# A change to a kernel

A Trainium2 kernel in raw Bass. Each change is traced through the code before it is run; then its result is given, and at the end why.

## The inputs

From the reference program:

~~~python
kernel_name = 'mk_seq_preln_d1_jaxref_r8_7ce3b1'
~~~

The reference program's inputs, by name, type and shape:

~~~text
L0_attn_x: float32 [4, 1024, 128]
L0_attn_Wqkv: float32 [128, 384]
L0_attn_Wout: float32 [128, 128]
L0_ffn_group_centroids: float32 [8, 128]
L0_ffn_expert_centroids: float32 [32, 128]
L0_ffn_bias: float32 [32]
L0_ffn_wg: float32 [32, 128, 256]
L0_ffn_wu: float32 [32, 128, 256]
L0_ffn_wd: float32 [32, 256, 128]
L0_ffn_sg: float32 [128, 256]
L0_ffn_su: float32 [128, 256]
L0_ffn_sd: float32 [256, 128]
~~~

## The kernel

This version passes the check below. Parts that the changes do not touch are left out, as marked.

~~~python
from collections import namedtuple
from contextlib import ExitStack
import concourse.bass as bass
from concourse import mybir
F32 = mybir.dt.float32
F32R = mybir.dt.float32r
BF16 = mybir.dt.bfloat16
U32 = mybir.dt.uint32
ALU = mybir.AluOpType
ACT = mybir.ActivationFunctionType
AX = mybir.AxisListType
P = 128
H, DH, WIN = 16, 8, 64
# ... lines 14 to 21 left out
PW = 2 * P
NX = 4
NU = PW // P * H // 4
NEG = -1e30
NE, NGR, TOPG, TOPK = 32, 8, 4, 4
EPG = NE // NGR
FF = 256
EPS = 1e-5
Tile = namedtuple("Tile", "n half b")
def tile_of(half, b):
    return Tile(2 * half + b, half, b)
def constants(N, T):
    import numpy as np
    cap = max(1, int(N / NE * TOPK * 1.25))
# ... lines 36 to 45 left out
    fields = {
# ... lines 47 to 56 left out
        "pair": ((p[:, None, None] * (N // P) + np.arange(N // P)[None, :, None]) * TOPK + np.arange(TOPK)).reshape(P, -1),
# ... lines 58 to 60 left out
    at, where = 0, {}
# ... lines 62 to 65 left out
def block_kernel(nc, x, w_qkv, w_out, group_c, expert_c, bias, w_g, w_u, w_d, s_g, s_u, s_d, const, out, where, cap):
    BT, T, D = x.shape
    N = BT * T
    NT = N // P
    NP = N // PW
    NSLOT = NE * cap
    ST = cap // P
    ROW = D + 2
    OOB = float(1 << 20)
# ... lines 75 to 81 stand in the diff
    def group_of(n):
        return [g for g, (first, last) in enumerate(GROUPS) if first <= 2 * n < last][0]
    NB = 3
    NZERO = 8
    FILL_ROWS = (0, 52, 103, P)
    NFILL = 4
    assert all(n * ST >= PW * k for k, n in enumerate(FILL_ROWS[:3])) and cap <= 3 * PW
    assert D == P and cap % P == 0 and NT % 2 == 0 and H * DH == D and T % PW == 0 and T // PW == NX
# ... lines 90 to 92 left out
    pairs_d = nc.dram_tensor("pair_results", [N * TOPK, D], F32, kind="Internal").ap()
    q_d = nc.dram_tensor("rotated_queries", [NP, NPART, DH, NS, NG * PW], BF16, kind="Internal").ap()
    k_d = nc.dram_tensor("rotated_keys", [NP, NPART, DH, NS, NG * (WIN + PW)], BF16, kind="Internal").ap()
    slots_v = slots_d.rearrange("(e p j) c -> e p (j c)", p=P, j=ST)
    pairs_v = pairs_d.rearrange("(p t k) d -> t p (k d)", p=P, k=TOPK)
    with ExitStack() as ctx:
# ... lines 99 to 103 left out
        bank = [bank_pairs[i // 2][:, i % 2] for i in range(8)]
        x_all = sb("x_all", [P, NT, D])
        xT_all = sb("xT_all", [P, WIN + N])
        xfT_all = xT_all[:, WIN:WIN + N]
# ... lines 108 to 114 left out
        wqkv = sb("wqkv", [P, 3 * D])
        wp = sb("wp", [P, 2, D])
        wsw = sb("wsw", [P, 2, D])
        wout = sb("wout", [P, D])
# ... lines 119 to 125 left out
        cent = sb("cent", [NGR + NE, D])
        cent_sq = sb("cent_sq", [NGR + NE, D])
# ... lines 128 to 132 left out
        st1 = sb("st1", [P, NT, 6])
        st2 = sb("st2", [P, 2, 6])
        mv1 = sb("mv1", [P, NT, 2])
        mv2 = sb("mv2", [P, 2, 2, 2])
        ve1 = sb("ve1", [P, NT])
        pn = sb("pn", [P, NT])
        off1 = sb("off1", [P, NT])
# ... lines 140 to 143 left out
        xn = sb("xn", [P, 2, D])
# ... lines 145 to 154 left out
        on = sb("on", [P, 2, D])
# ... lines 156 to 177 left out
        sgw = sb("sgw", [P, FF])
        suw = sb("suw", [P, FF])
        sdw = sb("sdw", [P, 2, D])
        wgu = sb("wgu", [P, 2, 2, FF])
        wdn = sb("wdn", [P, 2, 2, D])
        fill = sb("fill", [P, ST, ROW])
        zero = sb("zero", [P, TOPK * D])
        xg = sb("xg", [P, 2, ST, ROW])
        ypair = sb("ypair", [P, 2, ST, 2])
        yidx = sb("yidx", [P, 2, ST], U32)
        with ExitStack() as attention_only:
            qS = sb("qS", [P, NX, NG, PW], BF16, attention_only)
            kS = sb("kS", [P, NX, NG, WIN + PW], BF16, attention_only)
            pt = sb("pt", [P, NU, 512], F32, attention_only)
# ... lines 192 to 195 left out
        sact = sb("sact", [P, 2, 2, 512])
        yout = sb("yout", [P, 2, ST, D])
        rload = sb("rload", [P, NR, TOPK, D])
        results = [rload[:, 2 * c:2 * c + 2] for c in range(NR // 2)]
        names = """const_loaded tab_loaded x_first x_next x_loaded wqkv_loaded attn_w_loaded w_loaded cent_loaded fill_done zero_done
        zeroed cent_sum cent_len cent_unit centT_done centT_evac casts pick_cast fills swapped strip_fill strip_pen key_lead
        st1_done mv1_done ve1_ready n_pow off1_ready xn_ready xnT_done xnT_evac proj_done rope_c rope_s rope_sum split_hi split_rest split_mid split_lo
        qk_written v_done v_evac v_prev vals_zero p1_scores p1_reduced negm mT_done mT_evac
        p2_scores exp_done pv_done pv_evac pvT_done recip onorm oT_done oT_evac wout_done x1_ready ln2 powers_set w_pow off2_ready unit_ready xf_ready xf_copied
        xfT_done xfT_evac router_done sc_ready route gate_exp gate_done sel_ready acc_ready pos_done
        pos_read slots slot_ready sh_gu sh_act sh_mul sh_down sh_added
        xgT_done xgT_hi xgT_lo wgu_hi wgu_lo gu_done h_act h_mul down_done y_evac ypair_ready yidx_ready half_sum comb_step stored""".split()
        S = namedtuple("Semaphores", names)(*[sem(n) for n in names])
# ... lines 209 to 216 left out
        def wait(eng, s, value):
            if not (isinstance(value, int) and value < 1):
                eng.wait_ge(s, value)
        def hold(eng):
            eng.nop(nofuse=True)
        def attention_steps(step):
            for tau in range(-1, NP + 6):
                step(*[tau - k if 0 <= tau - k < NP else None for k in (-1, 0, 2, 3, 4, 5, 6)])
        def lagged_steps(eng, step, count, ahead):
            FIRST = 3
            LAST = FIRST + (count - 1 - FIRST) // 2 * 2
            lags = range(-1 if ahead else 0, 2)
            def straight(n):
                step(*[tile_of((n - k) // 2, (n - k) % 2) if 0 <= n - k < count else None for k in lags])
            for n in range(-1 if ahead else 0, FIRST):
                straight(n)
            with eng.Fori(0, (LAST - FIRST) // 2) as i:
                for c in range(2):
# ... lines 235 to 244 stand in the diff
            sp.dma_start(x_all[:, 0:4, :], x_v[:, 0:4, :]).then_inc(S.x_first, 16)
            sp.dma_start(cst[:, :], const[:, 0:TAB]).then_inc(S.const_loaded, 16)
            sp.dma_start(x_all[:, 4:12, :], x_v[:, 4:12, :]).then_inc(S.x_next, 16)
            sp.dma_start(tabs[:, :, :], const[:, TAB:TAB + 2 * T].rearrange("p (w t) -> p w t", w=2))\
              .then_inc(S.tab_loaded, 16)
            sp.wait_ge(S.wqkv_loaded, 16)
            sp.dma_start(x_all[:, 12:NT, :], x_v[:, 12:NT, :]).then_inc(S.x_loaded, 16)
            def load_wgu(e, c):
# ... lines 253 to 258 left out
            def zero_pairs():
                per = NT // NZERO
                for i in range(NZERO):
                    sp.dma_start(pairs_d.rearrange("(p t k) d -> p t (k d)", p=P, k=TOPK)[:, i * per:(i + 1) * per],
                                 zero[:, :].unsqueeze(1).broadcast_to([P, per, TOPK * D])).then_inc(S.zeroed, 16)
            def fill_slots(part, first, last):
                per = NE // NFILL
                lo, hi = FILL_ROWS[part:part + 2]
                for i in range(first, last):
                    sp.dma_start(slots_v[i * per:(i + 1) * per, lo:hi].rearrange("e p c -> p e c"),
                                 fill[lo:hi, :, :].rearrange("p j c -> p (j c)").unsqueeze(1)
                                 .broadcast_to([hi - lo, per, ST * ROW])).then_inc(filled[part], 16)
            def write_part(m, a):
                for w, (to, (first, step, count), lead) in enumerate(((q_d, Q_SLOTS[a], WIN), (k_d, K_SLOTS[a], 0))):
                    if w and a == 0:
                        sp.wait_ge(S.key_lead, m + 1)
                    rows = to[m, first:first + step * (count - 1) + 1:step].rearrange("n d s (g t) -> (d s g) n t", g=NG)
# ... lines 276 to 280 left out
            for m in range(NP):
# ... lines 282 to 287 left out
                wait(sp, S.p2_scores, NU * (m - NX + 1))
# ... lines 289 to 299 left out
                if m == NX:
                    sp.dma_start(sgw[:, :], s_g).then_inc(S.w_loaded, 16)
                    sp.dma_start(suw[:, :], s_u).then_inc(S.w_loaded, 16)
                    sp.dma_start(sdw[:, :, :], s_d.rearrange("(c p) n -> p c n", c=2)).then_inc(S.w_loaded, 16)
# ... lines 304 to 308 left out
            for b in range(NB):
                sp.wait_ge(dispatched[b], 16 * 2 * TOPK * len(range(b, NP, NB)))
# ... lines 311 to 329 left out
            for b in range(2):
                sp.wait_ge(y_sent[b], 16 * ST * (NE // 2))
# ... lines 332 to 339 left out
            for q in range(NR // 2, NT // 2):
# ... lines 341 to 343 left out
        def _(pool):
# ... lines 345 to 349 left out
            g.memset(fill[:, :, 0:D], 0.0).then_inc(S.fill_done, 1)
            g.memset(fill[:, :, D:D + 1], OOB).then_inc(S.fill_done, 1)
            g.memset(fill[:, :, D + 1:ROW], 0.0).then_inc(S.fill_done, 1)
# ... lines 353 to 370 left out
            def step(n, f, p, s, w, r, z):
                y = z - 1 if z is not None and 0 < z and z - 1 + 4 < NP else None
                def dispatch(m, j, k):
                    g.indirect_dma_start(
                        out=slots_d, out_offset=bass.IndirectOffsetOnAxis(ap=sidx[:, m % NB, j, k:k + 1], axis=0),
                        in_=xfe[:, m % NB, j, k, :], in_offset=None, bounds_check=NSLOT - 1,
                        oob_is_err=False).then_inc(dispatched[m % NB], 16)
                def paced(maxima_done):
                    if p is not None:
                        pool.wait_ge(S.p1_reduced, NU * p + maxima_done)
# ... lines 381 to 428 left out
            attention_steps(step)
            pool.wait_ge(S.zeroed, 16 * NZERO)
            def scatter(e, c, more):
                pool.wait_ge(S.yidx_ready, e + 1)
                for j in range(ST):
                    if j == 3 and more:
                        pool.wait_ge(S.h_mul, 4 * e + 8)
                    pool.wait_ge(S.y_evac, ST * e + (j + 1))
                    hold(pool)
                    g.indirect_dma_start(
                        out=pairs_d, out_offset=bass.IndirectOffsetOnAxis(ap=yidx[:, c, j:j + 1], axis=0),
                        in_=yout[:, c, j, :], in_offset=None, bounds_check=N * TOPK - 1,
# ... lines 441 to 447 left out
        def _(act):
            a = nc.scalar
            act.dma_start(wqkv[:, :], w_qkv).then_inc(S.wqkv_loaded, 16)
            act.dma_start(cent[0:NGR, :], group_c).then_inc(S.cent_loaded, 16)
            act.dma_start(cent[NGR:NGR + NE, :], expert_c).then_inc(S.cent_loaded, 16)
            act.dma_start(wout[:, :], w_out).then_inc(S.attn_w_loaded, 16)
            act.dma_start(bias_b[:, :], bias.rearrange("(o e) -> o e", o=1).broadcast_to([P, NE]))\
               .then_inc(S.attn_w_loaded, 16)
            act.wait_ge(S.cent_loaded, 32)
            a.activation(cent_sq[:, :], cent[:, :], ACT.Square, accum_out=cent_n[:, 0:1]).then_inc(S.cent_sum, 1)
# ... lines 458 to 463 stand in the diff
                        wait(act, S.pv_done, 2 * (s - 1) + (j + 1))
                        for st in range(NS):
                            u = 4 * j + NS * c + st
                            act.wait_ge(S.p2_scores, NU * s + (u + 1))
                            a.activation(pt[:, u], bank[2 + st][:, :], ACT.Exp, scale=QK_SCALE).then_inc(S.exp_done, 1)
                def values_out(m, j):
                    if m is not None:
                        act.wait_ge(S.pv_done, 2 * m + (j + 1))
                        wait(act, S.pvT_done, 2 * m - 1 + j)
                        a.copy(pvT[:, j], bank[6][:, :]).then_inc(S.pv_evac, 1)
# ... lines 474 to 481 left out
                if n is not None:
                    act.wait_ge(S.off1_ready, group_of(n) + 1)
                    wait(act, S.xnT_done, n)
                    for t in (2 * n, 2 * n + 1):
                        a.activation(xn[:, t % 2], x_all[:, t, :], ACT.Identity, bias=off1[:, t:t + 1], scale=pn[:, t:t + 1])\
                         .then_inc(S.xn_ready, 1)
                exponentials(0, 0)
                if r is not None:
                    act.wait_ge(S.off2_ready, r + 1)
                    wait(act, dispatched[r % NB], 16 * 2 * TOPK * (r // NB))
                    for j in range(2):
                        a.activation(xfe[:, r % NB, j, :, 0:D], x_all[:, 2 * r + j:2 * r + j + 1, :].broadcast_to([P, TOPK, D]),
                                     ACT.Identity, bias=off2[:, j:j + 1], scale=pout[:, r % 2, 0, j:j + 1])\
                         .then_inc(S.xf_ready, 1)
                if z is not None:
                    act.wait_ge(S.route, 16 * z + 15)
                    wait(act, S.gate_done, 2 * z)
# ... lines 499 to 504 stand in the diff
                if f is not None:
                    lead = parts[:, f % 2, :, 1, 0:WIN]
                    wait(act, S.qk_written, 16 * 6 * (f - 1))
                    if f % NX:
                        act.wait_ge(S.split_lo, f)
                        a.copy(lead, parts[:, 1 - f % 2, :, 1, PW:]).then_inc(S.key_lead, 1)
                    else:
                        a.copy(lead, field("zero").unsqueeze(2).broadcast_to([P, 3, WIN])).then_inc(S.key_lead, 1)
                    act.wait_ge(S.rope_sum, f + 1)
                    wait(act, S.qk_written, 16 * 6 * (f - 1))
                    a.copy(parts[:, f % 2, 0, :, WIN:], rr[:, :, :]).then_inc(S.split_hi, 1)
                if s is None:
                    middle()
                if r is not None:
                    a.copy(xfe[:, r % NB, :, :, D:D + 1],
                           pair[:, 2 * TOPK * r:2 * TOPK * (r + 1)].rearrange("p (j k o) -> p j k o", j=2, o=1))\
                     .then_inc(S.xf_copied, 1)
                values_out(s, 0)
# ... lines 523 to 528 stand in the diff
                    if p == 0:
                        act.wait_ge(S.vals_zero, 1)
                        act.wait_ge(S.fills, 3)
                    wait(act, S.pv_done, 2 * (p - 1))
                    new = bank[4][:, 0:PW].rearrange("p (j h d) -> p j h d", j=2, h=H)
                    b = p % 2
                    a.copy(vals[:, b, :, 1, :, 0:DH], new).then_inc(S.v_evac, 1)
                    a.copy(vals[WIN:P, b, :, 0, :, 0:DH], new[0:WIN]).then_inc(S.v_evac, 1)
# ... lines 537 to 539 left out
                        a.copy(vals[0:WIN, b, 0, 0, :, 0:DH], vals[WIN:P, 1 - b, 1, 1, :, 0:DH]).then_inc(S.v_prev, 1)
                if s is not None:
                    middle()
                if f == 1:
                    a.copy(pick[:, :, :], field("head_rows").unsqueeze(2).broadcast_to([P, NG, P])).then_inc(S.pick_cast, 1)
                exponentials(1, 1)
                if p is not None:
                    act.wait_ge(S.mT_done, p + 1)
# ... lines 548 to 560 stand in the diff
                        act.wait_ge(S.gu_done, 8 * e.n + (4 * ch + 2 * h + 1))
                        a.activation(hact[:, e.b, h, ch * CH:(ch + 1) * CH], bank[2 + h][:, 0:CH], ACT.Silu)\
                         .then_inc(S.h_act, 1)
                if en is not None:
                    act.wait_ge(wgu_arrived[en.b], 32 * (en.half + 1))
                    wait(act, S.gu_done, 8 * (en.n - 1))
                    a.copy(wgu_parts[:, en.b, 0], wgu[:, en.b]).then_inc(S.wgu_hi, 1)
                if e is not None:
                    wait(act, S.down_done, e.n - 1)
                    silu(0)
                if ed is not None:
                    act.wait_ge(S.down_done, ed.n + 1)
                    wait(act, y_sent[ed.b], 16 * ST * ed.half)
                    act.wait_ge(S.ypair_ready, ed.n + 1)
                    hold(act)
                    for j in range(ST):
                        a.activation(yout[:, ed.b, j], bank[6 + j // 4][:, j % 4 * D:(j % 4 + 1) * D], ACT.Copy,
                                     scale=ypair[:, ed.b, j, 1:2]).then_inc(S.y_evac, 1)
# ... lines 579 to 585 stand in the diff
            act.wait_ge(S.stored, 16 * NT // 2)
        @block.tensor
        def _(pe):
# ... lines 589 to 594 stand in the diff
                    if u == 0:
                        pe.wait_ge(S.casts, 6)
                        pe.wait_ge(S.centT_evac, 1)
                        pe.wait_ge(S.strip_fill, 2)
                        pe.wait_ge(S.strip_pen, 1)
                    if u == NU * p:
                        pe.wait_ge(strips[p % NX], 16 * 2 * NS * (p // NX + 1))
                    wait(pe, S.p1_reduced, u)
                    for st in range(NS):
                        rows = slice(STRIP * st, STRIP * (st + 1))
                        for hb in range(2):
                            mm(bank[st][hb * WIN:(hb + 1) * WIN, :].rearrange("p (c j) -> p c j", c=4),
                               ident_b[rows, rows], maskq_b[rows, :].unsqueeze(1).broadcast_to([STRIP, 4, P]),
                               start=True, stop=False, skip_group_check=True)
                    for i in range(4):
                        for st in range(NS):
                            rows = slice(STRIP * st, STRIP * (st + 1))
                            for hb in range(2):
                                at = j * P + hb * WIN
                                last = mm(bank[st][hb * WIN:(hb + 1) * WIN, i * P:(i + 1) * P],
# ... lines 615 to 619 left out
                def second_scores(j, c):
                    u = NU * s + 4 * j + NS * c
# ... lines 622 to 625 left out
                    if u == NU * s:
                        pe.wait_ge(S.mT_evac, s + 1)
                    wait(pe, S.exp_done, u)
                    for st in range(NS):
                        rows = slice(STRIP * st, STRIP * (st + 1))
                        mm(bank[2 + st][:, :].rearrange("p (c j) -> p c j", c=4), maskq_b[rows, :],
                           eye2_b[rows, :].unsqueeze(1).broadcast_to([STRIP, 4, P]),
                           start=True, stop=False, skip_group_check=True)
                    for i in range(4):
                        for st in range(NS):
                            rows = slice(STRIP * st, STRIP * (st + 1))
                            mm(bank[2 + st][:, i * P:(i + 1) * P], pick[rows, 4 * c + i, :], mT[rows, j * P:(j + 1) * P],
                               start=False, stop=False, skip_group_check=True)
                    for i in range(4):
                        for hb in range(2):
                            for st in range(NS):
                                rows = slice(STRIP * st, STRIP * (st + 1))
                                at = j * P + hb * WIN
                                last = mm(bank[2 + st][:, i * P + hb * WIN:i * P + (hb + 1) * WIN],
# ... lines 645 to 649 left out
                def weighted_values(m, j, c):
                    pe.wait_ge(S.exp_done, NU * m + 4 * j + NS * (c + 1))
                    if c == 0:
                        wait(pe, S.pv_evac, 2 * m + j)
                        wait(pe, S.onorm, m)
                    for i in range(0, 4, 2):
                        for hb in range(2):
                            for ii in (i, i + 1):
                                for st in range(NS):
# ... lines 659 to 661 left out
                                    last = mm(bank[6][32 * (h % 4):32 * (h % 4 + 1), to:to + WIN],
# ... lines 663 to 674 left out
                def projection_swapped():
# ... lines 676 to 678 left out
                    for c in range(2):
                        last = mm(bank[5][:, c * PW:(c + 1) * PW], wsw[:, c], xT_all[:, WIN + f * PW:WIN + (f + 1) * PW],
                                  start=True, stop=True)
                    last.then_inc(S.proj_done, 1)
                def projection():
# ... lines 684 to 688 left out
                    for c in range(2):
                        last = mm(bank[4][:, c * PW:(c + 1) * PW], wp[:, c], xT_all[:, WIN + f * PW:WIN + (f + 1) * PW],
# ... lines 691 to 708 left out
                if w is not None:
                    pe.wait_ge(S.pv_evac, 2 * w + 2)
                    pe.wait_ge(S.mT_evac, min(w + 2, NP))
                    wait(pe, S.x1_ready, w)
# ... lines 713 to 717 left out
                if z is not None:
                    pe.wait_ge(S.sel_ready, z + 1)
                    wait(pe, S.acc_ready, z)
                    pe.wait_ge(S.v_evac, 3 * min(z + 4, NP))
                    both = bank[4][:, 0:2 * NE].rearrange("p (j e) -> p j e", j=2)
                    m = marks[:, z % 2]
                    mm(both, before_b[:, :], m[:, 1:3], start=True, stop=False, skip_group_check=True)
                    mm(both, ones_b[:, :], m[:, 0:1].broadcast_to([P, 2, NE]), start=False, stop=False,
# ... lines 726 to 731 stand in the diff
                    first_scores(0, 1)
                if f is not None and s is not None:
                    projection()
                if s is not None:
                    second_scores(0, 1)
                if w is not None:
                    pe.wait_ge(S.onorm, w + 1)
                    for j in range(2):
# ... lines 740 to 748 left out
                if w is not None:
                    pe.wait_ge(S.oT_evac, w + 1)
                    for j in range(2):
                        last = mm(bank[7][:, PW + j * D:PW + (j + 1) * D], oT[:, j * P:(j + 1) * P], wout[:, :],
                                  start=True, stop=True)
                    last.then_inc(S.wout_done, 1)
                if r is not None:
# ... lines 756 to 760 left out
                    for j in range(2):
                        last = nc.tensor.transpose(bank[5][:, j * P:(j + 1) * P], xfe[:, r % NB, j, 0, 0:D], ident)
# ... lines 763 to 765 left out
                if p is not None:
# ... lines 767 to 771 left out
                    for j in range(2):
                        at = WIN + p * PW + j * P
                        last = mm(bank[4][:, j * D:(j + 1) * D], xT_all[:, at:at + P], wqkv[:, 2 * D:3 * D],
                                  start=True, stop=True)
                    last.then_inc(S.v_done, 1)
                if p is not None:
                    first_scores(1, 1)
                if r is not None:
                    pe.wait_ge(S.xfT_evac, r + 1)
                    for j in range(2):
                        at = PW + j * (NGR + NE)
# ... lines 783 to 788 stand in the diff
                if p is not None:
                    pe.wait_ge(S.negm, 2 * p + 2)
                    if w is not None:
                        pe.wait_ge(S.x1_ready, w + 1)
                    for j in range(2):
                        last = nc.tensor.transpose(bank[7][:, :].bitcast(BF16)[:, j * P:(j + 1) * P],
# ... lines 795 to 827 stand in the diff
                        for w in range(2):
                            wait(pe, (S.h_act, S.h_mul)[w],
                                 4 * e.n + (2 * ch + h - 1) if not isinstance(e.n, int) or e.n else 2 * ch + h - 1)
                            for wp, xp in ((0, 0), (0, 1), (1, 0)):
                                last = mm(bank[2 + 2 * w + h][:, 0:CH],
                                          wgu_parts[:, e.b, wp, w, h * P:(h + 1) * P],
                                          xgT_parts[:, e.b, xp, ch * CH:(ch + 1) * CH],
                                          start=(wp + xp == 0), stop=(wp == 1))
                            last.then_inc(S.gu_done, 1)
                if en is not None:
                    pe.wait_ge(xg_arrived[en.b], 16 * (en.half + 1))
                    wait(pe, S.xgT_lo, 2 * en.n)
                    for j in range(ST):
                        tt = nc.tensor.transpose(bank[j // 4][:, j % 4 * P:(j % 4 + 1) * P], xg[:, en.b, j, 0:D],
                                                 ident[:, :])
                        if j == 3 or j == ST - 1:
# ... lines 844 to 849 left out
                if ed is not None:
                    pe.wait_ge(wdn_arrived[ed.b], 16 * (ed.half + 1))
                    pe.wait_ge(S.h_mul, 4 * ed.n + 4)
                    wait(pe, S.y_evac, ST * ed.n)
                    for j in range(ST):
                        for h in range(2):
                            last = mm(bank[6 + j // 4][:, j % 4 * D:(j % 4 + 1) * D],
                                      hact[:, ed.b, h, j * P:(j + 1) * P], wdn[:, ed.b, h, :],
                                      start=(h == 0), stop=(h == 1))
                    last.then_inc(S.down_done, 1)
                if e is not None:
                    gate_up(1)
# ... lines 862 to 868 stand in the diff
            v.memset(ones_b[:, :], 1.0).then_inc(S.casts, 1)
            dve.wait_ge(S.wqkv_loaded, 16)
            for w in range(2):
                given = wqkv[:, w * D:(w + 1) * D].rearrange("p (g s c i) -> p c i s g", s=NS, c=2, i=HALF)
                into = wsw[:, w].rearrange("p (c i s g) -> p c i s g", c=2, i=HALF, s=NS)
                for c in range(2):
                    v.tensor_copy(into[:, c], given[:, 1 - c]).then_inc(S.swapped, 1)
                v.tensor_copy(wp[:, w].rearrange("p (d s g) -> p d s g", s=NS, g=NG),
                              wqkv[:, w * D:(w + 1) * D].rearrange("p (g s d) -> p d s g", s=NS, d=DH))\
                 .then_inc(S.swapped, 1)
            def statistics(first, last):
                for t in range(first, last):
                    v.bn_stats(st1[:, t], x_all[:, t, :]).then_inc(S.st1_done, 1)
# ... lines 882 to 885 left out
            def variances(group):
                first, last = GROUPS[group]
                dve.wait_ge(S.mv1_done, last)
                v.tensor_scalar(ve1[:, first:last], mv1[:, first:last, 1], EPS, None, ALU.add).then_inc(S.ve1_ready, 1)
            def offsets(group):
                first, last = GROUPS[group]
                dve.wait_ge(S.n_pow, group + 1)
                v.scalar_tensor_tensor(off1[:, first:last], mv1[:, first:last, 0], -1.0, pn[:, first:last], ALU.mult, ALU.mult)\
                 .then_inc(S.off1_ready, 1)
            dve.wait_ge(S.x_first, 16)
            for g in range(2):
                statistics(*GROUPS[g])
# ... lines 898 to 903 stand in the diff
                by_head = lambda bk: bk[:, :].rearrange("p (h d) -> p h d", h=H)
                def maxima(j, c):
                    dve.wait_ge(S.p1_scores, NU * p + 4 * j + NS * (c + 1))
                    v.tensor_reduce(mx[:, j, :, 4 * c:4 * c + 4], bank_pairs[0][:, :, :].rearrange("p s (c j) -> p s c j", c=4),
                                    AX.X, ALU.max).then_inc(S.p1_reduced, NS)
                top = mx[:, :, :, :].rearrange("p j s g -> p (j s) g")
                minus_part = lambda part: mp[:, :, :, part * NG:(part + 1) * NG].rearrange("p j s g -> p (j s) g")
                def minus():
                    dve.wait_ge(S.p1_reduced, NU * (p + 1))
# ... lines 913 to 915 left out
                    v.tensor_scalar(minus_part(0), top, -1.0, None, ALU.mult).then_inc(S.negm, 1)
                    dve.wait_ge(S.negm, 2 * p + 1)
                    v.scalar_tensor_tensor(minus_part(1), top, -1.0, minus_part(0), ALU.mult,
                                           ALU.subtract).then_inc(S.negm, 1)
                def rotate():
# ... lines 921 to 930 left out
                    for q, (t, bk, done) in ((1, (tb, bank[5], S.rope_s)), (0, (ta, bank[4], S.rope_c))):
                        dve.wait_ge(S.proj_done, 2 * f + 2 - q)
                        v.tensor_tensor(t[:, :, :], bk[:, :].rearrange("p (c t) -> p c t", c=2),
                                        tabs[:, q:q + 1, at:at + PW].broadcast_to([P, 2, PW]), ALU.mult).then_inc(done, 1)
# ... lines 935 to 939 left out
                    v.tensor_tensor(rr[:, :, :], ta[:, :, :], tb[:, :, :], ALU.add).then_inc(S.rope_sum, 1)
# ... lines 941 to 950 left out
                def low():
# ... lines 952 to 954 left out
                def normalise():
# ... lines 956 to 960 left out
                    v.tensor_tensor(on[:, :, :].rearrange("p j (h d) -> p j h d", h=H), sums[:, :, :, 0:DH],
                                    rec[:, :, :].unsqueeze(3).broadcast_to([P, 2, H, DH]), ALU.mult).then_inc(S.onorm, 1)
                def add_attention():
                    dve.wait_ge(S.wout_done, w + 1)
                    xs = x_all[:, 2 * w:2 * w + 2, :]
                    v.tensor_tensor(xs, xs, bank[7][:, PW:2 * PW].rearrange("p (j d) -> p j d", j=2), ALU.add)\
                     .then_inc(S.x1_ready, 1)
                def second_stats():
                    dve.wait_ge(S.x1_ready, w + 1)
# ... lines 970 to 976 left out
                def lengths():
# ... lines 978 to 980 left out
                    v.tensor_scalar(pin[:, 0:2], var.unsqueeze(1).broadcast_to([P, 2, 2]), EPS, None, ALU.add).then_inc(S.ln2, 1)
                    v.tensor_scalar(pin[:, 2], var, float(D), 1e-24 * EPS, ALU.mult, ALU.max).then_inc(S.ln2, 1)
                def second_norm():
                    dve.wait_ge(S.w_pow, r + 1)
                    wait(dve, S.xf_ready, 2 * r)
                    v.scalar_tensor_tensor(off2[:, :], mv2[:, r % 2, :, 0], -1.0, pout[:, r % 2, 0], ALU.mult, ALU.mult)\
                     .then_inc(S.off2_ready, 1)
                    v.tensor_tensor(unit[:, :], pout[:, r % 2, 1], pout[:, r % 2, 2], ALU.mult).then_inc(S.unit_ready, 1)
                def scores():
                    dve.wait_ge(S.router_done, r + 1)
                    dve.wait_ge(S.unit_ready, r + 1)
                    v.tensor_tensor(sc[:, :, :], bank[5][:, PW:PW + 2 * (NGR + NE)].rearrange("p (j e) -> p j e", j=2),
                                    unit[:, :].unsqueeze(2).broadcast_to([P, 2, NGR + NE]), ALU.mult)\
# ... lines 994 to 997 left out
                    v.tensor_tensor(es[:, :, :], sc[:, :, NGR:NGR + NE],
                                    bias_b[:, :].unsqueeze(1).broadcast_to([P, 2, NE]), ALU.add).then_inc(S.route, 1)
                def groups():
# ... lines 1001 to 1013 left out
                    v.tensor_reduce(gsel[:, :, :], geq[:, :, :, :], AX.X, ALU.add).then_inc(S.route, 1)
                def masked():
                    dve.wait_ge(S.route, 16 * r + 7)
                    v.tensor_scalar(gpen[:, :, :], gsel[:, :, :], 1e9, -1e9, ALU.mult, ALU.add).then_inc(S.route, 1)
                    v.tensor_tensor(by_group(es2[:, :, :]), by_group(es[:, :, :]),
                                    gsel[:, :, :].unsqueeze(3).broadcast_to([P, 2, NGR, EPG]), ALU.mult)\
                     .then_inc(S.route, 1)
                    dve.wait_ge(S.route, 16 * r + 9)
                    v.tensor_tensor(by_group(es[:, :, :]), by_group(es2[:, :, :]),
                                    gpen[:, :, :].unsqueeze(3).broadcast_to([P, 2, NGR, EPG]), ALU.add)\
# ... lines 1024 to 1036 left out
                def mark():
# ... lines 1038 to 1043 left out
                    with nc.allow_low_precision("marks are 0 or 1"):
                        v.tensor_reduce(marks[:, r % 2, 1:3], oh[:, :, :, :].rearrange("p j k e -> p j e k"), AX.X, ALU.add)\
                         .then_inc(S.sel_ready, 1)
                def totals():
# ... lines 1048 to 1050 left out
                    with nc.allow_low_precision("whole numbers under 256"):
                        v.tensor_reduce(marks[:, 1 - r % 2, 0], marks[:, r % 2].rearrange("p a e -> p e a"), AX.X, ALU.add)\
                         .then_inc(S.acc_ready, 1)
                def places():
# ... lines 1055 to 1059 left out
                    v.scalar_tensor_tensor(place[:, :, :], over[:, :, :], OOB, both, ALU.mult, ALU.add)\
                     .then_inc(S.pos_read, 1)
                def chosen():
                    dve.wait_ge(S.pos_read, z + 1)
                    v.tensor_tensor(ohp[:, :, :, :], oh[:, :, :, :],
                                    place[:, :, :].unsqueeze(2).broadcast_to([P, 2, TOPK, NE]), ALU.mult).then_inc(S.slots, 1)
                    dve.wait_ge(S.slots, 2 * z + 2)
                    wait(dve, dispatched[z % NB], 16 * 2 * TOPK * (z // NB))
                    with nc.allow_low_precision("one whole number and zeros"):
                        v.tensor_reduce(sidx[:, z % NB], ohp[:, :, :, :], AX.X, ALU.add).then_inc(S.slot_ready, 1)
                def gates():
                    dve.wait_ge(S.gate_exp, 2 * z + 2)
                    v.reciprocal(exr[:, :], exs[:, :]).then_inc(S.gate_done, 1)
                    dve.wait_ge(S.gate_done, 2 * z + 1)
                    v.tensor_tensor(xfe[:, z % NB, :, :, D + 1], ex4[:, :, :],
                                    exr[:, :].unsqueeze(2).broadcast_to([P, 2, TOPK]), ALU.mult).then_inc(S.gate_done, 1)
                def at(m, operation, *args):
                    if m is not None:
                        operation(*args)
# ... lines 1079 to 1089 stand in the diff
                at(z, chosen)
                at(w, normalise)
                at(p, maxima, 0, 1)
# ... lines 1093 to 1098 stand in the diff
                at(w, add_attention)
                at(w, second_stats)
                at(p, maxima, 1, 1)
                at(p, minus)
                at(w, lengths)
                at(r, scores)
                at(r, groups)
                if s is not None:
                    at(f, low)
                at(r, masked)
# ... lines 1109 to 1114 stand in the diff
                                 v.tensor_copy(before_b[:, :], field("before")),
                                 v.tensor_copy(maskq_b[:, :], field("maskq")),
                                 v.tensor_copy(eye2_b[:, :], field("eye2")),
                                 v.tensor_copy(marks[:, 0, 0], field("first"))):
                        copy.then_inc(S.casts, 1)
                    dve.wait_ge(S.cent_len, 3)
                    v.tensor_scalar(cent_sq[:, :], cent[:, :], cent_n[:, 2:3], None, ALU.mult).then_inc(S.cent_unit, 1)
                    dve.wait_ge(S.centT_done, 1)
                    v.tensor_copy(centT[:, :], bank[0][:, 0:NGR + NE]).then_inc(S.centT_evac, 1)
# ... lines 1124 to 1145 stand in the diff
                for k in range(2):
                    dve.wait_ge(S.half_sum, q + 1)
                    if k:
                        dve.wait_ge(S.comb_step, CSTEPS * q + 1)
                    v.tensor_tensor(xp, xp, two[:, :, k], ALU.add).then_inc(S.comb_step, 1)
            def expert_step(en, e, ed):
                def times_up(ch):
                    for h in range(2):
# ... lines 1154 to 1156 left out
                        v.tensor_tensor(hs, hs, bank[4 + h][:, 0:CH], ALU.mult).then_inc(S.h_mul, 1)
                if ed is not None:
                    dve.wait_ge(S.ypair_ready, ed.n + 1)
                    wait(dve, y_sent[ed.b], 16 * ST * ed.half)
# ... lines 1161 to 1175 left out
                if en is not None:
                    dve.wait_ge(S.wgu_hi, en.n + 1)
                    v.tensor_tensor(wgu_parts[:, en.b, 1], wgu[:, en.b], wgu_parts[:, en.b, 0].bitcast(F32),
                                    ALU.subtract).then_inc(S.wgu_lo, 1)
                if e is not None:
                    times_up(1)
                if en is not None:
                    wait(dve, S.yidx_ready, en.n - 1)
# ... lines 1184 to 1199 stand in the diff
def kernel(**inputs):
    import numpy as _np
    import concourse.bacc as _bacc
    from concourse import mybir as _mybir
    from concourse.bass_utils import run_bass_kernel_spmd as _run
    nc = _bacc.Bacc("TRN2", target_bir_lowering=False, num_devices=1)
    arrays, args = {}, []
    for name in _INS:
# ... lines 1208 to 1218 left out
~~~

## The check

Each version is built for the chip and then run in the instruction-level simulator with its race detector on. The run must end, and the outputs must be finite and agree with the reference within bounds. A version can fail by a data race, a semaphore race, a deadlock, NaN or inf, wrong values, a read of memory that it has not written, or a refusal by the build. The simulator fills memory that was never written with NaN and refuses most reads of bytes that still belong to an earlier tile.

## Change 1, to the kernel above

~~~diff
--- before.py
+++ after.py
@@ -75,7 +75,9 @@
     QK_SCALE = float(DH) ** -0.5
     CH = cap // 2
     TAB = where["cos"][0]
-    SHARED_EARLY = 2
+    NM = N // 512
+    DRAIN = 4
+    EARLY = 6
     NR = 16
     CSTEPS = 2
     GROUPS = ((0, 2), (2, 4), (4, 12), (12, 20), (20, 28), (28, 32))
@@ -235,10 +237,6 @@
                     step(*[tile_of(i + (FIRST + c - k) // 2, (FIRST + c - k) % 2) for k in lags])
             for n in range(LAST, count + 1):
                 straight(n)
-        def shared_steps(step, start, end):
-            for m in range(start, end + 1):
-                step(tile_of(m // 2, m % 2) if m < end else None,
-                     tile_of((m - 1) // 2, (m - 1) % 2) if m > start else None)
         block = ctx.enter_context(nc.Block())
         @block.sync
         def _(sp):
@@ -458,6 +456,11 @@
             act.wait_ge(S.const_loaded, 16)
             a.copy(vals[:, :, :, :, :, :].rearrange("p x j b h c -> p (x j b h c)"),
                    field("zero").broadcast_to([P, 2 * 2 * 2 * H * 32])).then_inc(S.vals_zero, 1)
+            def shared_silu(m):
+                for h in range(2):
+                    act.wait_ge(S.sh_gu, 4 * m + (2 * h + 1))
+                    wait(act, S.sh_down, m - 1)
+                    a.activation(sact[:, m % 2, h], bank[h][:, :], ACT.Silu).then_inc(S.sh_act, 1)
             def step(n, f, p, s, w, r, z):
                 def exponentials(j, c):
                     if s is not None:
@@ -499,6 +502,10 @@
                     for j in range(2):
                         a.activation(ex4[:, j], ed4[:, j], ACT.Exp, accum_out=exs[:, j:j + 1]).then_inc(S.gate_exp, 1)
                 exponentials(0, 1)
+                if w == NP - 1:
+                    shared_silu(0)
+                if r == NP - 1:
+                    shared_silu(2)
                 if w is not None:
                     act.wait_ge(S.oT_done, w + 1)
                     a.copy(oT[:, :], bank[7][:, 0:PW]).then_inc(S.oT_evac, 1)
@@ -523,6 +530,10 @@
                 if r is not None:
                     act.wait_ge(S.xfT_done, r + 1)
                     a.copy(xfT_all[:, r * PW:(r + 1) * PW], bank[5][:, 0:PW]).then_inc(S.xfT_evac, 1)
+                if w == NP - 1:
+                    shared_silu(1)
+                if r == NP - 1:
+                    shared_silu(3)
                 exponentials(1, 0)
                 if p is not None:
                     act.wait_ge(S.v_done, p + 1)
@@ -548,13 +559,8 @@
                     wait(act, S.p2_scores, NU * p)
                     a.copy(mT[:, :], bank[7][:, :].bitcast(BF16)[:, 0:PW]).then_inc(S.mT_evac, 1)
             attention_steps(step)
-            def shared_step(m, _):
-                if m is not None:
-                    for h in range(2):
-                        act.wait_ge(S.sh_gu, 4 * m.n + (2 * h + 1))
-                        wait(act, S.sh_down, m.n - 1)
-                        a.activation(sact[:, m.b, h], bank[h][:, :], ACT.Silu).then_inc(S.sh_act, 1)
-            shared_steps(shared_step, 0, SHARED_EARLY)
+            for m in range(DRAIN, EARLY):
+                shared_silu(m)
             def expert_step(en, e, ed):
                 def silu(ch):
                     for h in range(2):
@@ -579,7 +585,8 @@
                 if e is not None:
                     silu(1)
             lagged_steps(act, expert_step, NE, True)
-            shared_steps(shared_step, SHARED_EARLY, N // 512)
+            for m in range(EARLY, NM):
+                shared_silu(m)
             with act.Fori(0, NT // 2) as i:
                 act.wait_ge(S.comb_step, CSTEPS * (i + 1))
                 act.dma_start(out_v[:, bass.ds(2 * i, 2), :], x_all[:, bass.ds(2 * i, 2), :]).then_inc(S.stored, 16)
@@ -589,6 +596,31 @@
             mm = nc.tensor.matmul
             pe.wait_ge(S.const_loaded, 16)
             pe.wait_ge(S.wqkv_loaded, 16)
+            def shared_gate_up(m):
+                if m == 0:
+                    pe.wait_ge(S.w_loaded, 16 * 3)
+                    pe.wait_ge(S.p1_reduced, NU * NP)
+                    pe.wait_ge(S.exp_done, NU * NP)
+                pe.wait_ge(S.xfT_evac, 2 * m + 2)
+                for h in range(2):
+                    cols = slice(h * P, (h + 1) * P)
+                    wait(pe, S.sh_act, 2 * m + (h - 1) if m else 0)
+                    mm(bank[h][:, :], sgw[:, cols], xfT_all[:, m * 512:(m + 1) * 512], start=True, stop=True).then_inc(S.sh_gu, 1)
+                    wait(pe, S.sh_mul, 2 * m + (h - 1) if m else 0)
+                    mm(bank[2 + h][:, :], suw[:, cols], xfT_all[:, m * 512:(m + 1) * 512], start=True, stop=True)\
+                      .then_inc(S.sh_gu, 1)
+            def shared_down(m):
+                pe.wait_ge(S.sh_mul, 2 * m + 2)
+                if m == 0:
+                    pe.wait_ge(S.onorm, NP)
+                if m == 1:
+                    pe.wait_ge(S.x1_ready, NP)
+                wait(pe, S.sh_added, m - 1)
+                for j in range(4):
+                    for h in range(2):
+                        last = mm(bank[6 + m % 2][:, j * D:(j + 1) * D], sact[:, m % 2, h, j * P:(j + 1) * P], sdw[:, h, :],
+                                  start=(h == 0), stop=(h == 1))
+                last.then_inc(S.sh_down, 1)
             def step(n, f, p, s, w, r, z):
                 def first_scores(j, c):
                     u = NU * p + 4 * j + NS * c
@@ -726,6 +758,11 @@
                        skip_group_check=True)
                     mm(both[:, 1], ones_b[:, :], m[:, 1], start=False, stop=True, skip_group_check=True)\
                       .then_inc(S.pos_done, 1)
+                if w == NP - 1:
+                    shared_gate_up(0)
+                if r == NP - 1:
+                    shared_gate_up(2)
+                    shared_down(1)
                 if f is not None and s is not None:
                     projection_swapped()
                 if p is not None:
@@ -783,6 +820,12 @@
                         last = mm(bank[5][:, at:at + NGR + NE], xfT_all[:, r * PW + j * P:r * PW + (j + 1) * P],
                                   centT[:, :], start=True, stop=True)
                     last.then_inc(S.router_done, 1)
+                if w == NP - 1:
+                    shared_gate_up(1)
+                    shared_down(0)
+                if r == NP - 1:
+                    shared_gate_up(3)
+                    shared_down(2)
                 if s is not None:
                     second_scores(1, 1)
                     weighted_values(s, 1, 0)
@@ -795,33 +838,15 @@
                                                    mp[:, j].rearrange("p s c -> p (s c)"), ident_b[:, :])
                     last.then_inc(S.mT_done, 1)
             attention_steps(step)
-            pe.wait_ge(S.w_loaded, 16 * 3)
-            pe.wait_ge(S.p1_reduced, NU * NP)
-            pe.wait_ge(S.exp_done, NU * NP)
+            for m in range(DRAIN, EARLY):
+                shared_gate_up(m)
+                shared_down(m - 1)
+            shared_down(EARLY - 1)
+            pe.wait_ge(S.sh_act, 2 * EARLY)
+            pe.wait_ge(S.sh_mul, 2 * EARLY)
+            pe.wait_ge(S.sh_added, EARLY)
             pe.wait_ge(S.pos_read, NP)
             pe.wait_ge(S.sc_ready, NP)
-            pe.wait_ge(S.pv_evac, 2 * NP)
-            pe.wait_ge(S.x1_ready, NP)
-            def shared_step(m, md):
-                if m is not None:
-                    for h in range(2):
-                        cols = slice(h * P, (h + 1) * P)
-                        wait(pe, S.sh_act, 2 * m.n + (h - 1) if not isinstance(m.n, int) or m.n else 0)
-                        mm(bank[h][:, :], sgw[:, cols], xfT_all[:, bass.ts(m.n, 512)], start=True, stop=True)\
-                          .then_inc(S.sh_gu, 1)
-                        wait(pe, S.sh_mul, 2 * m.n + (h - 1) if not isinstance(m.n, int) or m.n else 0)
-                        mm(bank[2 + h][:, :], suw[:, cols], xfT_all[:, bass.ts(m.n, 512)], start=True, stop=True)\
-                          .then_inc(S.sh_gu, 1)
-                if md is not None:
-                    pe.wait_ge(S.sh_mul, 2 * md.n + 2)
-                    wait(pe, S.sh_added, md.n - 1)
-                    for j in range(4):
-                        for h in range(2):
-                            last = mm(bank[4 + md.b][:, j * D:(j + 1) * D], sact[:, md.b, h, j * P:(j + 1) * P],
-                                      sdw[:, h, :], start=(h == 0), stop=(h == 1))
-                    last.then_inc(S.sh_down, 1)
-            shared_steps(shared_step, 0, SHARED_EARLY)
-            pe.wait_ge(S.sh_added, SHARED_EARLY)
             def expert_step(en, e, ed):
                 def gate_up(ch):
                     for h in range(2):
@@ -862,7 +887,12 @@
             lagged_steps(pe, expert_step, NE, True)
             pe.wait_ge(S.h_act, 4 * NE)
             pe.wait_ge(S.h_mul, 4 * NE)
-            shared_steps(shared_step, SHARED_EARLY, N // 512)
+            pe.wait_ge(S.y_evac, ST * NE)
+            for m in range(EARLY, NM):
+                shared_gate_up(m)
+                if m > EARLY:
+                    shared_down(m - 1)
+            shared_down(NM - 1)
         @block.vector
         def _(dve):
             v = nc.vector
@@ -898,6 +928,16 @@
                 variances(g)
             for g in range(2):
                 offsets(g)
+            def shared_product(m):
+                for h in range(2):
+                    dve.wait_ge(S.sh_act, 2 * m + (h + 1))
+                    dve.wait_ge(S.sh_gu, 4 * m + (2 * h + 2))
+                    v.tensor_tensor(sact[:, m % 2, h], sact[:, m % 2, h], bank[2 + h][:, :], ALU.mult).then_inc(S.sh_mul, 1)
+            def shared_add(m):
+                dve.wait_ge(S.sh_down, m + 1)
+                xs = x_all[:, 4 * m:4 * m + 4, :]
+                v.tensor_tensor(xs, xs, bank[6 + m % 2][:, :].rearrange("p (t d) -> p t d", d=D), ALU.add)\
+                 .then_inc(S.sh_added, 1)
             def step(n, f, p, s, w, r, z):
                 row = lambda t: x_all[:, t, :]
                 by_group = lambda ap: ap.rearrange("p j (g e) -> p j g e", g=NGR)
@@ -1079,11 +1119,11 @@
                 if s is None:
                     at(f, rotate)
                     at(f, rest)
+                    at(f, low)
                     if f is not None:
                         offsets(f + 2)
                     if f == 2:
                         offsets(5)
-                    at(f, low)
                 at(p, maxima, 0, 0)
                 at(r, second_norm)
                 at(z, places)
@@ -1093,6 +1133,11 @@
                 if s is not None:
                     at(f, rotate)
                 at(z, gates)
+                if w == NP - 1:
+                    shared_product(0)
+                if r == NP - 1:
+                    shared_product(2)
+                    shared_add(1)
                 at(p, maxima, 1, 0)
                 if s is not None:
                     at(f, rest)
@@ -1109,6 +1154,12 @@
                 at(r, experts)
                 at(r, mark)
                 at(r, totals)
+                if w == NP - 1:
+                    shared_product(1)
+                    shared_add(0)
+                if r == NP - 1:
+                    shared_product(3)
+                    shared_add(2)
                 if f == 0:
                     dve.wait_ge(S.const_loaded, 16)
                     for copy in (v.tensor_copy(ident_b[:, :], ident),
@@ -1124,22 +1175,15 @@
                     dve.wait_ge(S.strip_fill, 2)
                     v.tensor_copy(kS[:, 0, :, 0:WIN], field("pen").unsqueeze(2).broadcast_to([P, NG, WIN])).then_inc(S.strip_pen, 1)
             attention_steps(step)
-            def shared_step(m, md):
-                if m is not None:
-                    for h in range(2):
-                        dve.wait_ge(S.sh_act, 2 * m.n + (h + 1))
-                        dve.wait_ge(S.sh_gu, 4 * m.n + (2 * h + 2))
-                        v.tensor_tensor(sact[:, m.b, h], sact[:, m.b, h], bank[2 + h][:, :], ALU.mult)\
-                         .then_inc(S.sh_mul, 1)
-                if md is not None:
-                    dve.wait_ge(S.sh_down, md.n + 1)
-                    xs = x_all[:, bass.ds(4 * md.n, 4), :]
-                    v.tensor_tensor(xs, xs, bank[4 + md.b][:, :].rearrange("p (t d) -> p t d", d=D), ALU.add)\
-                     .then_inc(S.sh_added, 1)
-            shared_steps(shared_step, 0, SHARED_EARLY)
+            for m in range(DRAIN, EARLY):
+                shared_product(m)
+                shared_add(m - 1)
+            shared_add(EARLY - 1)
             def combine(q):
                 c = q % (NR // 2)
                 dve.wait_ge(r_arrived[c], 16 * (q // (NR // 2) + 1))
+                if q == 0:
+                    dve.wait_ge(S.sh_added, NM)
                 two = results[c]
                 v.tensor_tensor(two[:, :, 0:2], two[:, :, 0:2], two[:, :, 2:TOPK], ALU.add).then_inc(S.half_sum, 1)
                 xp = x_all[:, 2 * q:2 * q + 2, :]
@@ -1184,16 +1228,12 @@
                     wait(dve, S.y_evac, ST * (en.n - 1))
                     v.tensor_copy(ypair[:, en.b], xg[:, en.b, :, D:ROW]).then_inc(S.ypair_ready, 1)
             lagged_steps(dve, expert_step, NE, True)
-            def shared_and_combine(m, md):
-                shared_step(m, md)
-                if md is not None and md.n > SHARED_EARLY and md.n < N // 512 - 1:
-                    q = 2 * (md.n - SHARED_EARLY - 1)
-                    dve.wait_ge(S.sh_added, md.n)
-                    combine(q)
-                    combine(q + 1)
-            shared_steps(shared_and_combine, SHARED_EARLY, N // 512)
-            dve.wait_ge(S.sh_added, N // 512)
-            for q in range(2 * (N // 512 - SHARED_EARLY - 2), NT // 2):
+            for m in range(EARLY, NM):
+                shared_product(m)
+                if m > EARLY:
+                    shared_add(m - 1)
+            shared_add(NM - 1)
+            for q in range(NT // 2):
                 combine(q)
 _INS = ["L0_attn_x", "L0_attn_Wqkv", "L0_attn_Wout", "L0_ffn_group_centroids", "L0_ffn_expert_centroids",
         "L0_ffn_bias", "L0_ffn_wg", "L0_ffn_wu", "L0_ffn_wd", "L0_ffn_sg", "L0_ffn_su", "L0_ffn_sd"]
~~~

### Trace

**Step 1. The hunks, in order.**
- Constants: `SHARED_EARLY` goes; `NM = N // 512`, `DRAIN = 4`, `EARLY = 6` come.
- `shared_steps` is removed.
- ACT: `shared_silu(m)` reads bank 0/1 and writes `sact[m % 2]`. It is called for 0 to 3 inside `step`, 4 and 5 after it, and 6 and 7 after the experts.
- PE: `shared_gate_up` writes banks 0 to 3; `shared_down` writes bank 6 or 7 (was 4 or 5). The waits around the experts change.
- DVE: `shared_product` and `shared_add` are placed likewise. `at(f, low)` moves ahead of `offsets`. All `combine` calls come after the last `shared_add`.

**Step 2. Numbers.** `GROUPS` ends at 32, so NT=32, N=4096, NP=16 and NM=8. NU=8, cap=640, ST=5. In `attention_steps`, tau runs -1 to 21, with p=tau-2, s=tau-3, w=tau-4, r=tau-5, z=tau-6. So w=15 falls at tau 19 (r=14, z=13, s None), and r=15 at tau 20 (z=14, w None). Tau 21 has only z=15. f, p and s are None in all three.

**Step 3. Are banks 0 to 3 free at tau 19?** `shared_gate_up(0)` waits `S.p1_reduced, NU * NP` = 128, after which every `maxima` read of banks 0/1 is done. It also waits `S.exp_done` 128, after which every exponential has read banks 2/3. The last of each came at tau 17 and 18, so both counts are reachable. `w_loaded` 48 comes from three SP loads at m=4. Columns 0:512 are r=0 and 1, covered by `xfT_evac` 2; for m=7 the wait is 16, all of r. Free and written.

**Step 4. Are banks 6 and 7 free?** Bank 6 takes the weighted values. The `onorm` wait guarding its reuse suggests that the transposed sums lie there too, and the `x1_ready` and `mT_evac` waits at the w stage point to bank 7 for the other half; the transposes themselves are left out. `shared_down(0)` waits `S.onorm, NP`, which closes both sums. The removed `pv_evac` 32 wait is covered by `pe.wait_ge(S.pv_evac, 2 * w + 2)` at w=15. Bank 7 also holds oT, whose evacuation PE awaits as `oT_evac` 16, and the output projection. `shared_down(1)` waits `x1_ready` 16 at tau 20. Later uses wait `sh_added, m - 1`: m=2 needs 1, m=3 needs 2. No stage at tau 20 or 21 writes bank 6 or 7 otherwise: p, s and w are None. Banks 4 and 5, still used by z and r, are no longer touched by the shared part.

**Step 5. Does `sact` lie over live attention buffers?** It is allocated after `attention_only` closes, so it reuses space from `qS`. It takes 2*2*512*4 = 8 KiB. With NS=2 and NG=8, `qS` is 16 KiB and `kS` 20 KiB, so `sact` ends well before `pt`. The last reads of `qS` and `kS` are `second_scores` of s=15, and `exp_done` 128 follows them. `shared_silu(0)` waits `sh_gu` 1, from a matmul behind that wait. DMA writes to the strips were awaited by PE through `strips[p % NX]`. So even a late `weighted_values` on `pt` is not disturbed.

**Step 6. Deadlock at tau 19.**
- PE: z matmuls, gate_up(0) with no shared wait, oT, wout, xf transposes, router, gate_up(1) needing `sh_act`/`sh_mul` 1,1,2,2, then down(0) needing `sh_mul` 2.
- ACT: xfe, gate exponentials, silu(0) on `sh_gu` 1 and 3, oT copy, xfT copy, silu(1) on 5 and 7.
- DVE: places, chosen, normalise, gates, product(0), add_attention, scores, experts, totals, product(1), add(0).

Product(0) needs only silu(0) and gate_up(0), both ahead of any PE wait on DVE's later work. `scores` needs the router, which PE issues before gate_up(1). Add(0) needs `sh_down` 1, which needs only product(0). No cycle.

**Step 7. Tau 20 and 21.** PE gate_up(2) waits 3,3,4,4, all produced at tau 19. Down(1) needs `sh_mul` 4. ACT silu(2) waits `sh_gu` 9 and 11 and `sh_down` 1. DVE product(2) then add(1) needs `sh_down` 2, issued right after gate_up(2) with no dependence on add(1). Gate_up(3) waits 5,5,6,6. Down(2) waits `sh_mul` 6 and `sh_added` 1; silu(3) waits `sh_down` 2. All are ahead in their queues. At tau 20 `second_norm` precedes product(2), so ACT's `off2_ready` 16 arrives before silu(2) is reached. Tau 21 adds no shared work.

**Step 8. m=4 and 5.** Gate_up(4) waits 7 and 8. Down(3): `sh_mul` 8, `sh_added` 2. Silu(5) needs `sh_down` 4, and down(3) precedes gate_up(5). Down(4) needs `sh_mul` 10 and `sh_added` 3; down(5) needs 12 and 4. DVE add(3) waits `sh_down` 4, with product(4) already done. It runs through.

**Step 9. Handover to the experts.** Transposes use banks 0/1: `sh_act` 12. Gate_up uses 2 to 5: `sh_mul` 12, `pos_read` 16 (bank 4), `sc_ready` 16 (bank 5). Down uses 6/7: `sh_added` 6. Each bank has its last reader awaited, so engine pairs do not meet in one bank, which the Trainium skill's PSUM page reports as an error.

**Step 10. Back from the experts.** `h_act` and `h_mul` free 2 to 5, and the new `S.y_evac, ST * NE` = 160 frees 6/7. Banks 0/1 were evacuated before the last expert matmuls could read the split parts. Gate_up(6) waits 11, 11, 12, 12; down(6) waits `sh_mul` 14 and `sh_added` 5, down(7) waits 16 and 6. Silu(6) and silu(7) wait `sh_down` 5 and 6. ACT and DVE use the same m order.

**Step 11. Is `x_all` safe?** `shared_add(m)` updates tiles 4m to 4m+3. ACT's xfe reads of r=2m and 2m+1 lie behind `xfT_evac` and the down matmul. At m=2, tiles 8 to 11 are r=4 and 5, long past. `combine(0)` waits `S.sh_added, NM` = 8, so the same-engine read after write that the VectorE page warns about is closed for every q. ACT's output DMA still waits `comb_step`, and no silu waits on a combine.

**Step 12. Does `low` before `offsets` starve ACT?** ACT at tau 0 needs `off1_ready` 2 for n=1, given before the loop. `low` at f=0 waits at most on ACT's splits of tau 0. ACT asks for 3 only at tau 1 (n=2, group 2), after `offsets(2)` at tau 0. At tau 1 and 2, n is 2 and 3, still group 2. The group order 2,3,4,5 is kept. The body of `low` is left out.

**Step 13. Legality and names.** Operands, shapes and dtypes match the old ones, with static slices for `bass.ts`. `shared_*` are defined before use in each block. Whether a left-out line names `SHARED_EARLY` cannot be seen; every printed use is gone.

**Step 14. Weighing.** No fault was found. The riskiest new access is the down projection into banks 6/7 while attention drains, closed by `pe.wait_ge(S.onorm, NP)` and `pe.wait_ge(S.x1_ready, NP)`. The residual risk is in unseen lines. The forecast is a pass.

Verdict before the run: it passes the check (chance of passing: 88 in 100).

### Result

The version passed the check. It also gave the right result on a Trainium2 chip.

## Why change 1 passed

A near version deadlocked:

~~~text
DeadlockException: Deadlock detected!
simulate(): machine quiescent with 7 timeline(s) still parked — deadlock:
  Core 0: ACT waits for PE, PE waits for ACT.
  The program has branches, so an instruction said to be still to come may never run.
  Core 0: ACT is stuck at I-2378 (EventSemaphore, just before kernel.py:463): sh_gu (Sem181) is 24 and must be >= 25. PE I-8204 (Matmult, kernel.py:606) would add 1, but comes 262 instructions after I-7827, where PE is stuck; 7 more instructions would add to it.
[cut]
~~~

From that version to this one:

~~~diff
--- before.py
+++ after.py
@@ -560,5 +560,5 @@
                     a.copy(mT[:, :], bank[7][:, :].bitcast(BF16)[:, 0:PW]).then_inc(S.mT_evac, 1)
             attention_steps(step)
-            for m in range(DRAIN, NM):
+            for m in range(DRAIN, EARLY):
                 shared_silu(m)
             def expert_step(en, e, ed):
@@ -586,4 +586,6 @@
                     silu(1)
             lagged_steps(act, expert_step, NE, True)
+            for m in range(EARLY, NM):
+                shared_silu(m)
             with act.Fori(0, NT // 2) as i:
                 act.wait_ge(S.comb_step, CSTEPS * (i + 1))
~~~

The place that breaks most easily is the point where ACT moves from the shared expert to the routed ones. Its block order must match PE's. PE issues `shared_gate_up` for m 4 and 5, then the expert loop, and m 6 and 7 only after `lagged_steps(pe, expert_step, NE, True)`. ACT matches this with `for m in range(DRAIN, EARLY):` before its experts and `for m in range(EARLY, NM):` after them.

The near version ran ACT's first loop to `NM`. `shared_silu(6)` then waits `sh_gu` for 4*6+1 = 25. PE has posted 6*4 = 24, which is the message's value. The eight increments of m 6 and 7 (I-8204 and "7 more") lie behind the experts. PE is parked at I-7827, likely at its first expert wait on ACT's splits such as `wgu_hi`; the message does not name that wait. ACT would post those only after the silu.

The rule comes from the message and the code: an engine that waits in program order cannot wait for work its partner issues only after needing that engine's later output.

Bank reuse in the drain is held by `pe.wait_ge(S.onorm, NP)`, `pe.wait_ge(S.x1_ready, NP)`, and `pe.wait_ge(S.y_evac, ST * NE)` after the experts. Removing these was not run.

The trace in hindsight. The forecast was right. Steps 6 to 8 walked the drain queues in order. Steps 9 and 10 carried the counts over the experts: `sh_act` 12 and `sh_added` 6 before, `y_evac` 5*32 = 160 after. Step 1 placed silu 6 and 7 after the experts, and step 10 noted the same m order; neither asked what the other placement would do, which is the near version's deadlock.

Step 4 rested on left-out lines for what banks 6 and 7 hold, and step 12 on the unseen body of `low`. Step 5's "`sact` ends well before `pt`" takes `sact` to start where `qS` does. Lines 192 to 195, just before it, are left out and may allocate other buffers there, so the printed code does not show the margin to `pt`. The result settles for this build that these doubts, and step 13's about `SHARED_EARLY`, hid no fault; it does not show the margin.

To carry over. When work shared by several in-order engines is split around another loop, check that each engine splits it at the same index. At the border, compare the first semaphore value awaited with the total its producer has posted before entering the loop.
